# A change to a kernel

A Trainium2 kernel in raw Bass. Each change is traced through the code before it is run; then its result is given, and at the end why.

## The inputs

From the reference program:

~~~python
kernel_name = 'mk_vit_tower_cls_d1_tok_img256_r4_22a362'
~~~

The reference program's inputs, by name, type and shape:

~~~text
x: float32 [4, 64, 64, 64]
cls_tok: float32 [1, 1, 64]
L0_tok_conv1_w: float32 [16, 64]
L0_tok_conv1_b: float32 [16]
L0_tok_bn_gamma: float32 [16]
L0_tok_bn_beta: float32 [16]
L0_tok_bn_mean: float32 [16]
L0_tok_bn_var: float32 [16]
L0_tok_conv2_w: float32 [9, 16]
L0_tok_conv2_b: float32 [9]
L0_attn_fwd_log_real: float32 [64]
L0_attn_fwd_imag: float32 [64]
L0_attn_fwd_log_Delta: float32 [64]
L0_attn_fwd_B_real: float32 [64, 64]
L0_attn_fwd_B_imag: float32 [64, 64]
L0_attn_fwd_C_real: float32 [64, 64]
L0_attn_fwd_C_imag: float32 [64, 64]
L0_attn_fwd_D: float32 [64]
L0_attn_bwd_log_real: float32 [64]
L0_attn_bwd_imag: float32 [64]
L0_attn_bwd_log_Delta: float32 [64]
L0_attn_bwd_B_real: float32 [64, 64]
L0_attn_bwd_B_imag: float32 [64, 64]
L0_attn_bwd_C_real: float32 [64, 64]
L0_attn_bwd_C_imag: float32 [64, 64]
L0_attn_bwd_D: float32 [64]
L0_ffn_W1: float32 [64, 256]
L0_ffn_b1: float32 [256]
L0_ffn_Wg: float32 [256, 8]
L0_ffn_bg: float32 [8]
L0_ffn_Wd: float32 [8, 256, 64]
L0_ffn_bd: float32 [8, 64]
~~~

## The kernel

This version passes the check below. Parts that the changes do not touch are left out, as marked.

~~~python
from contextlib import ExitStack
import numpy as np
import concourse.bass as bass
from concourse import mybir
ALU = mybir.AluOpType
ACT = mybir.ActivationFunctionType
AX = mybir.AxisListType
F32 = mybir.dt.float32
F32R = mybir.dt.float32r
B, C, HW = 4, 64, 64
CR, TAPS = 16, 9
F = HW
NS = 64
HID, EX = 256, 8
PAIRS = C * HW // 2
CH = 512
NCH = B * PAIRS // CH
TILES = CH // 128
# ... lines 19 to 24 left out
class Tower:
    def __init__(self, nc, ctx, arrays, out):
# ... lines 27 to 29 left out
        self.W1, self.b1, self.Wg, self.bg, self.Wd, self.bd = arrays[26:]
        self.out = out
        def sb(name, shape, dt=F32):
            return ctx.enter_context(nc.sbuf_tensor(name, shape, dt))
        self.hT = sb("hT", [128, B, 2, QUADS])
        self.hC = sb("hC", [128, B])
        self.ident = sb("ident", [128, 128])
        self.center = sb("center", [128, 128])
        self.W1d = sb("W1d", [128, HID])
# ... lines 39 to 45 stand in the diff
        def sb(name, shape, dt=F32):
            return ctx.enter_context(nc.sbuf_tensor(name, shape, dt))
        self.uC = sb("uC", [128, B])
        self.mean2 = sb("mean2", [128, 2])
        self.LV = [sb(f"LV{n}", [128, 11, 128], F32R) for n in range(2)]
        self.N = [sb(f"N{n}", [128, 2, 2, 5, F], F32R) for n in range(2)]
        self.KI = [sb(f"KI{n}", [128, 2, 2, 2, F], F32R) for n in range(2)]
        self.decay = sb("decay", [128, 2])
# ... lines 54 to 56 left out
class Matrices:
    def __init__(self, nc, ctx):
        def sb(name, shape):
            return ctx.enter_context(nc.sbuf_tensor("m_" + name, shape, F32))
# ... lines 61 to 66 left out
        self.S = sb("S", [128, 40, 2])
# ... lines 68 to 73 left out
        self.ffn_in = ctx.enter_context(nc.semaphore("ffn_in"))
# ... lines 75 to 90 left out
def setup(nc, g, m):
    with ExitStack() as ctx:
        def sb(name, shape, dt=F32):
            return ctx.enter_context(nc.sbuf_tensor("s0_" + name, shape, dt))
        def ps(name, shape):
            return ctx.enter_context(nc.psum_tensor("p0_" + name, shape, F32))
        def sem(name):
            return ctx.enter_context(nc.semaphore("s0_" + name))
        rows = sb("rows", [8, 2, NS])
# ... lines 100 to 112 left out
        pS = ps("S", [128, 4, 2])
# ... lines 114 to 128 left out
        img, raw, S = m.img, m.raw, m.S
        with nc.Block() as block:
# ... lines 131 to 135 left out
            def _(v):
# ... lines 137 to 147 left out
                def copy(o, a):
                    link(vec.tensor_copy(o, a))
# ... lines 150 to 160 left out
                copy(spread6[:], g.ident[0:CR, 0:CR].unsqueeze(1).broadcast_to([CR, 6, CR]))
                link(vec.tensor_reduce(own[0:96], g.ident[0:96, 0:96].rearrange("p (r i o) -> p i r o", r=3, i=2),
                                       AX.XY, ALU.add))
                copy(g.center[:], g.ident[:])
                for h in range(2):
                    s = slice(64 * h, 64 * h + 64)
                    ts(g.center[s, s], g.ident[s, s], -1.0 / F, None, ALU.add)
                v.wait_ge(conv_in, 16 * 8)
                copy(w1d[:], w1o[:].unsqueeze(1).broadcast_to([CR, 2, C]))
                copy(wkd[:, 0:6 * CR].rearrange("k (r o) -> k r o", r=6), wk[:, 0:CR].unsqueeze(1).broadcast_to([TAPS, 6, CR]))
                copy(wkd[:, 6 * CR:], wk[:, CR:].broadcast_to([TAPS, 2]))
                count("conv_laid")
                v.wait_ge(ssm_in, 16 * 8)
                copy(rows[:, 1, :], rows[:, 0, :])
                count("ssm_laid")
                v.wait_ge(w_spread, 1)
                copy(m.ysc[:, 0:5], pN[:])
                cb, ga, be, mu, va = (m.ysc[:, n:n + 1] for n in range(5))
                ts(m.ysc[:, 5:6], va, BN_EPS, None, ALU.add)
                count("bnvar")
                copy(w2[:], pB[:])
                for b2 in range(2):
                    r = slice(C * b2, C * b2 + C)
                    copy(m.conv1L[r, :, CR * b2:CR * b2 + CR], pA[r, :].unsqueeze(1).broadcast_to([C, 3, CR]))
                copy(w2p[:, 0, :], w2[:])
                tt(w2p[:, 1, :], w2[:], w2p[:, 0, :], ALU.subtract)
                copy(w2s[:], w2p[:, 0, :])
                copy(w2s[32:64], w2p[32:64, 1, :])
                b2 = slice(3 * 2 * CR, YROWS)
                ts(w2s[b2], w2p[b2, 0, :], g.ident[b2, 96:97], None, ALU.mult)
                stt(w2s[b2], w2p[b2, 1, :], g.ident[b2, 97:98], w2s[b2], ALU.mult, ALU.add)
                for i in range(2):
                    ts(m.conv2L[:, :, C * i:C * i + C], w2s[:].unsqueeze(2).broadcast_to([YROWS, TAPS, C]),
                       own[:, i:i + 1], None, ALU.mult)
                v.wait_ge(sined, 1)
                link(vec.reciprocal(m.ysc[:, 7:8], m.ysc[:, 6:7]))
                tt(m.ysc[:, 6:7], ga, m.ysc[:, 7:8], ALU.mult)
                tt(m.ysc[:, 7:8], cb, mu, ALU.subtract)
                stt(m.ysc[:, 7:8], m.ysc[:, 7:8], m.ysc[:, 6:7], be, ALU.mult, ALU.add)
                s = lambda n: S[:, n, :]
                v.wait_ge(ssm_turned, 1)
                copy(raw[:], pS[:])
# ... lines 203 to 209 left out
                ts(s(5), s(3), 1.0 / (2 * np.pi), magic, ALU.mult, ALU.add)
                ts(s(6), s(5), -magic, None, ALU.add)
# ... lines 212 to 214 left out
                stt(s(7), s(6), -p1, s(3), ALU.mult, ALU.add)
                stt(s(7), s(6), -p2, s(7), ALU.mult, ALU.add)
                stt(s(7), s(6), -p3, s(7), ALU.mult, ALU.add)
# ... lines 218 to 223 left out
                tt(s(14), s(14), s(15), ALU.add)
                ts(s(14), s(14), 1e-12, None, ALU.max)
                link(vec.reciprocal(s(15), s(14)))
# ... lines 227 to 229 left out
                for d in range(2):
                    copy(Cin[:, d, 2, :], Cin[:, d, 0, :])
# ... lines 232 to 235 left out
                ts(s(10), s(10), -2.0, 1.0, ALU.mult, ALU.add)
                tt(s(11), s(4), s(10), ALU.mult)
                tt(s(12), s(4), s(8), ALU.mult)
                ts(s(18), s(11), -1.0, None, ALU.add)
                tt(s(19), s(16), s(18), ALU.mult)
                tt(s(20), s(17), s(12), ALU.mult)
                tt(s(19), s(19), s(20), ALU.subtract)
                tt(s(20), s(16), s(12), ALU.mult)
                tt(s(21), s(17), s(18), ALU.mult)
                tt(s(20), s(20), s(21), ALU.add)
# ... lines 246 to 252 left out
            def _(sp):
                def image(bp):
                    sp.dma_start(img[:, bp, HW:HW + HW * HW],
                                 g.x[2 * bp:2 * bp + 2].rearrange("b c h w -> (b c) (h w)")).then_inc(img_in, 16)
                sp.dma_start(w1o[:, :], g.conv1_w).then_inc(conv_in, 16)
                sp.dma_start(wk[:, 0:CR], g.conv2_w).then_inc(conv_in, 16)
                sp.dma_start(wk[:, CR:CR + 1], g.conv2_b.rearrange("(k a) -> k a", a=1)).then_inc(conv_in, 16)
                for n, v in enumerate((g.conv1_b, g.bn_gamma, g.bn_beta, g.bn_mean, g.bn_var)):
                    sp.dma_start(bn5[:, n:n + 1], v.rearrange("(p a) -> p a", a=1)).then_inc(conv_in, 16)
                image(0)
                for d, (_, _, _, _, _, Cr, Ci, _) in enumerate((g.ssm_f, g.ssm_b)):
                    sp.dma_start(Cin[:, d, 0, :], Cr).then_inc(c_in, 16)
                    sp.dma_start(Cin[:, d, 1, :], Ci).then_inc(c_in, 16)
                image(1)
                sp.wait_ge(img_in, 32)
            @block.gpsimd
            def _(pool):
# ... lines 270 to 273 left out
                nc.gpsimd.iota(g.rank[:], pattern=[[-1, EX]], base=EX, channel_multiplier=0,
# ... lines 275 to 277 left out
                nc.gpsimd.memset(g.bd8[:], 0.0)
# ... lines 279 to 284 left out
            def _(act):
                dirs = (g.ssm_f, g.ssm_b)
                for n, at in enumerate((0, 1, 2, 7)):
                    for d in range(2):
                        act.dma_start(rows[2 * n + d:2 * n + d + 1, 0, :], dirs[d][at].rearrange("(a p) -> a p", a=1)).then_inc(ssm_in, 16)
# ... lines 290 to 300 left out
            def _(pe):
# ... lines 302 to 307 left out
                nc.tensor.transpose(pS[:].rearrange("p n d -> p (n d)"), rows[:].rearrange("n r s -> n (r s)"),
# ... lines 309 to 318 left out
def state_matrices(nc, pool, g, m, sem):
    S, turn, M = m.S, m.turn, m.M
# ... lines 321 to 330 left out
    def square(to, z):
# ... lines 332 to 334 left out
        gp.tensor_tensor(s(33), s(30), s(31), ALU.subtract)
        gp.tensor_scalar(s(35), s(32), 2.0, None, ALU.mult)
        tt(s(34), s(30), s(31), ALU.add)
        ts(s(34), s(34), -1.0, 2.0, ALU.mult, ALU.add)
# ... lines 339 to 348 left out
    for k in range(QUADS.bit_length() - 1):
        n = 2 ** k
        for d in range(2):
# ... lines 352 to 354 left out
            gp.tensor_tensor(g.tab[:, d, 0, n:2 * n], half[0][:, 0], half[1][:, 1], ALU.subtract)
            tt(g.tab[:, d, 1, n:2 * n], half[0][:, 1], half[1][:, 0], ALU.add)
    turned, kept = m.by_im, m.by_re
    def times(o, a, re, im, sign):
        gp.tensor_scalar(turned[:], a, im, None, ALU.mult)
        ts(kept[:], a, re)
        gp.tensor_tensor(o[:, 0], kept[:, 0], turned[:, 1], ALU.subtract if sign > 0 else ALU.add)
        tt(o[:, 1], kept[:, 1], turned[:, 0], ALU.add if sign > 0 else ALU.subtract)
    pool.wait_ge(m.b_in, 16 * 8)
    for d in range(2):
        ts(m.Bm[64:128, d, 1, :], m.Bm[64:128, d, 1, :], -1.0)
    for d in range(2):
        col = lambda n: S[:, n, d:d + 1]
        at = lambda e: M[:, d, :, slot_m(d, e), :]
        times(at(0), m.Bm[:, d], col(19), col(20), 1)
        for e in range(4):
            times(at(e + 1), at(e), col(11), col(12), 1)
        gp.tensor_copy(m.M0[:, d], at(0)[:, 0:1].broadcast_to([128, 2, F]))
# ... lines 373 to 379 stand in the diff
        sp.dma_start(m.Bm[64:128, d, 0, :], Bi).then_inc(m.b_in, 16)
        sp.dma_start(m.Bm[0:64, d, 1, :], Bi).then_inc(m.b_in, 16)
        sp.dma_start(m.Bm[64:128, d, 1, :], Br).then_inc(m.b_in, 16)
    for par in range(2):
        sp.dma_start(g.W1d[F * par:F * par + F, :], g.W1).then_inc(m.ffn_in, 16)
    sp.dma_start(g.hC[0:F, 0:1], g.cls_tok.rearrange("a b f -> f (a b)")).then_inc(m.ffn_in, 16)
    sp.dma_start(g.b1c[:], g.b1.rearrange("(h p) -> p h", p=128), allow_slow_non_contiguous=True).then_inc(m.ffn_in, 16)
    sp.dma_start(g.WgT[:], g.Wg.rearrange("(h p) e -> p h e", p=128)).then_inc(m.ffn_in, 16)
    for h in range(2):
# ... lines 389 to 396 stand in the diff
        def ps(name, shape):
            return ctx.enter_context(nc.psum_tensor("mat_" + name, shape, F32))
        K0 = ctx.enter_context(nc.sbuf_tensor("mat_K0", [128, 2, F], F32))
        pT = [ps(f"T{i}", [128, 4, 128]) for i in range(3)]
        pK = ps("K", [128, 2, 4, F])
        turned = ctx.enter_context(nc.semaphore("mat_turned"))
        k_made = ctx.enter_context(nc.semaphore("mat_k_made"))
        step = ctx.enter_context(nc.semaphore("mat_step"))
        highs = ctx.enter_context(nc.semaphore("mat_highs"))
        with nc.Block() as block:
            @block.tensor
            def _(pe):
# ... lines 409 to 413 left out
                for n, (d, which, slot) in enumerate(LV_PLAN):
                    last = nc.tensor.transpose(pT[n // 4][:, n % 4, :], m.M[:, d, which, slot:slot + 2, :], g.ident[:])
# ... lines 416 to 418 left out
            def _(act):
                nc.scalar.copy(g.N[0][:], m.N[:]).then_inc(highs, 1)
                for n in range(3):
                    k = 4 if n < 2 else 3
                    act.wait_ge(turned, n + 1)
                    nc.scalar.copy(g.LV[0][:, 4 * n:4 * n + k, :], pT[n][:, 0:k, :]).then_inc(highs, 1)
            @block.vector
            def _(v):
                lo, hi = slice(0, 64), slice(64, 128)
                power = lambda d, k: pK[:, d, k if d == FWD else 3 - k, :]
                v.wait_ge(k_made, 1)
                for d in range(2):
                    for r in (lo, hi):
                        last = nc.vector.scalar_tensor_tensor(out=K0[r, d, :], in0=g.ident[r, r], scalar=m.raw[r, 3, d:d + 1],
                                                              in1=power(d, 0)[r], op0=ALU.mult, op1=ALU.add)
# ... lines 434 to 443 left out
                for d in range(2):
                    for r, which, j, k in plans[d]:
                        nc.vector.tensor_tensor(g.KI[1][r, d, which, j, :], value(d, r, k), g.KI[0][r, d, which, j, :],
                                                ALU.subtract)
                for n in range(3):
                    k = 4 if n < 2 else 3
                    v.wait_ge(highs, n + 2)
                    nc.vector.tensor_tensor(g.LV[1][:, 4 * n:4 * n + k, :], pT[n][:, 0:k, :], g.LV[0][:, 4 * n:4 * n + k, :],
                                            ALU.subtract)
            @block.gpsimd
            def _(pool):
                nc.gpsimd.tensor_copy(g.hC[0:F, 1:B], g.hC[0:F, 0:1].broadcast_to([F, B - 1]))
                pool.wait_ge(highs, 1)
                nc.gpsimd.tensor_tensor(g.N[1][:], m.N[:], g.N[0][:], ALU.subtract)
# ... lines 458 to 461 left out
def involution(nc, g, m):
# ... lines 463 to 466 left out
    with ExitStack() as ctx:
        def sem(name):
            return ctx.enter_context(nc.semaphore("inv_" + name))
# ... lines 470 to 495 left out
        with nc.Block() as block:
# ... lines 497 to 533 left out
            def _(act):
                act.wait_ge(onesrow, 1)
                def relu(bp, hc, u):
# ... lines 537 to 540 left out
                    nc.scalar.activation(yf[:], pY[:], ACT.Relu, bias=m.ysc[:, 7:8], scale=m.ysc[:, 6:7])
                    if bp > 0 or not (isinstance(hc, int) and hc < 2):
                        act.wait_ge(weighed, (n - 1) * TAPS)
                    nc.scalar.activation(ysb[u][0:3 * 2 * CR, :], pY[:], ACT.Relu, bias=m.ysc[:, 7:8],
                                         scale=m.ysc[:, 6:7]).then_inc(relued, 1)
                def body(bp, hc, u, following):
# ... lines 547 to 552 left out
                    for r in range(2):
                        last = nc.scalar.copy(dst[:, r, 2 * bp:2 * bp + 2, :, bass.ds(2 * hc, 2)], src[:, r])
# ... lines 555 to 559 left out
            def _(v):
# ... lines 561 to 568 left out
                def part(bp, hc, u):
                    v.wait_ge(relued, bp * CPI + hc + 1)
                    low = slice(2 * 2 * CR, 3 * 2 * CR)
                    nc.vector.tensor_tensor(ysb[u][low], yf[low], ysb[u][low], ALU.subtract).then_inc(parted, 1)
                def body(bp, hc, u, following):
                    n = bp * CPI + hc
                    for k in range(TAPS):
# ... lines 576 to 581 left out
                        rows = m.img[:, bp, bass.ds(hc * CH + (1 + dh) * HW, CH)].rearrange("p (r w) -> p r w", w=HW)
                        nc.vector.tensor_tensor(prod[:, k, :, lo:hi], pW[k % NW][:, :, lo:hi],
                                                rows[:, :, lo + dw:hi + dw], ALU.mult).then_inc(filtered, 1)
# ... lines 585 to 591 left out
            def _(sp):
                load_rest(sp, g, m)
def layer_norm(nc, g):
    NP, W = NCH // 2, 2 * 8 + 2
    with ExitStack() as ctx:
        def sem(name):
            return ctx.enter_context(nc.semaphore(f"ln_{name}"))
        def sb(name, shape):
            return ctx.enter_context(nc.sbuf_tensor(f"ln_{name}", shape, F32))
        def ps(name, shape):
            return ctx.enter_context(nc.psum_tensor(f"ln_p{name}", shape, F32))
        uflat = sb("u", [128, NCH * CH])
# ... lines 604 to 617 left out
        picked = sem("picked")
# ... lines 619 to 637 left out
        def make_low(eng, engine, n):
            eng.wait_ge(high_made, n + 1)
            cols = slice(n * CH, n * CH + CH)
            engine.tensor_tensor(low_flat[:, cols], uflat[:, cols], high_flat[:, cols], ALU.subtract)
        def at_least(i, n):
            return not isinstance(i, int) or i >= n
        with nc.Block() as block:
            @block.tensor
            def _(pe):
# ... lines 647 to 651 left out
                def spreads(i):
                    for n in range(2):
                        pe.wait_ge(picked, 2 * i + n + 1)
# ... lines 655 to 684 left out
            def _(act):
                def squares(i, n):
# ... lines 687 to 689 left out
                    nc.scalar.copy(uflat[:, bass.ds((2 * i + n) * CH, CH)], pM[n][:])
# ... lines 691 to 694 left out
                def high(i):
                    for n in range(2):
                        act.wait_ge(scaled, 2 * i + n + 1)
                        cols = bass.ds((2 * i + n) * CH, CH)
                        nc.scalar.copy(high_flat[:, cols], uflat[:, cols]).then_inc(high_made, 1)
# ... lines 700 to 708 left out
                nc.scalar.copy(g.uC[:], pX[:])
# ... lines 710 to 712 left out
            def _(v):
                def keep(i):
                    v.wait_ge(summed, 2 * i + 2)
                    if isinstance(i, int) and i == 0:
                        nc.vector.memset(var[:, W - 2:W], 1.0).then_inc(beside_set, 1)
                        v.wait_ge(beside_set, 1)
                        nc.vector.tensor_scalar(var[0:B, W - 2:W], pV[0:B, W - 2:W], LN_EPS, None, ALU.add)
                    nc.vector.tensor_scalar(var[:, 0:W - 2], pV[:, 0:W - 2], LN_EPS, None, ALU.add).then_inc(kept, 1)
                def factors(i):
                    k = STEPS * i
                    v.wait_ge(rooted, i + 1)
                    nc.vector.reciprocal(guess[:], root[:]).then_inc(newton, 1)
# ... lines 725 to 729 left out
                    nc.vector.tensor_scalar(corr[:], corr[:], -0.5, 1.5, ALU.mult, ALU.add).then_inc(newton, 1)
# ... lines 731 to 737 left out
                def pick(i):
# ... lines 739 to 741 left out
                    for n in range(2):
                        nc.vector.tensor_copy(st[n][:].rearrange("p j (r f) -> p (j r) f", r=2),
                                              factor[:, 8 * n:8 * n + 8].unsqueeze(2).broadcast_to([128, 8, F])).then_inc(picked, 1)
# ... lines 745 to 755 left out
                nc.vector.tensor_copy(st_cls[:].rearrange("p (r f) -> p r f", r=2),
                                      factor[0:B, W - 2:W].unsqueeze(2).broadcast_to([B, 2, F])).then_inc(cls_made, 1)
                v.wait_ge(cls_made, 4)
                nc.vector.tensor_tensor(g.uC[:], pX[:], g.uC[:], ALU.mult)
                for n in range(NCH - LAST, NCH):
                    make_low(v, nc.vector, n)
            @block.gpsimd
            def _(pool):
                for n in range(NCH - LAST):
                    make_low(pool, nc.gpsimd, n)
def state_space(nc, g):
# ... lines 767 to 769 left out
    with ExitStack() as ctx:
        def sem(name):
            return ctx.enter_context(nc.semaphore("ssm_" + name))
        def sb(name, shape):
            return ctx.enter_context(nc.sbuf_tensor("ssm_" + name, shape, F32))
# ... lines 775 to 812 left out
        with nc.Block() as block:
# ... lines 814 to 883 left out
            def _(v):
# ... lines 885 to 889 left out
                def step(b, s, n0):
# ... lines 891 to 898 left out
                    nc.vector.tensor_tensor(r[:, 0, :], r[:, 0, :], r[:, 1, :], ALU.add).then_inc(turned, 1)
                    v.wait_ge(turned, n + 1)
                    initial = 0.0 if h == 0 else z[(s - 1) % 2][:, CH - 1:CH]
                    nc.vector.tensor_tensor_scan(zz[:], g.decay[:, d:d + 1].broadcast_to([128, CH]), r[:, 0, :], initial,
                                                 ALU.mult, ALU.add).then_inc(scanned, 1)
# ... lines 904 to 909 left out
                    for t in range(2):
                        last = nc.vector.tensor_tensor(after(zP[t][1], d, h), back[t][:], after(zP[t][0], d, h), ALU.subtract)
                    last.then_inc(stated, 1)
                v.wait_ge(cls_g, 2)
                nc.vector.tensor_tensor(zP[0][1][:, FWD, 0:1], pY[0][:, 0:1], zP[0][0][:, FWD, 0:1], ALU.subtract).then_inc(start, 1)
# ... lines 915 to 921 left out
            def _(act):
                act.wait_ge(cls_y, 1)
                nc.scalar.copy(zP[0][0][:, FWD, 0:1], pY[0][:, 0:1]).then_inc(cls_g, 1)
                nc.scalar.activation(act_c[:, 0:1], pY[1][0:F, 0:1], ACT.Gelu).then_inc(cls_g, 1)
                def high(b, s):
                    act.wait_ge(backed, b * STEPS + s + 1)
                    for t in range(2):
                        last = nc.scalar.copy(after(zP[t][0], *ORDER[s]), back[t][:])
# ... lines 930 to 954 left out
            def _(pool):
                pool.wait_ge(cls_g, 2)
                nc.gpsimd.tensor_tensor(g.hC[0:F, :], g.hC[0:F, :], act_c[:, 0:1].broadcast_to([F, B]), ALU.add).then_inc(cls_a, 1)
                pool.wait_ge(cls_a, 1)
                def batch(b):
                    for n in range(YPB):
                        pool.wait_ge(gelued, b * YPB + n + 1)
                        if n < YPB - 1:
# ... lines 963 to 966 left out
                            nc.gpsimd.tensor_tensor(t, t, act_y[n % 4][:], ALU.add).then_inc(summed, 1)
                        else:
                            c = g.hC[0:F, bass.ds(b, 1)]
                            nc.gpsimd.tensor_tensor(c, c, act_c[:, 1:2], ALU.add).then_inc(summed, 1)
                for b in range(B):
                    batch(b)
def experts(nc, g):
    ITEMS = NCH + 1
    AHEAD = 4
    NH = 6
    TPI = 2 * TILES
    TPB = 4
    NB = TPI // TPB
    GATE = 11
    with ExitStack() as ctx:
        def sem(name):
            return ctx.enter_context(nc.semaphore("ex_" + name))
        def sb(name, shape, dt=F32):
            return ctx.enter_context(nc.sbuf_tensor("ex_" + name, shape, dt))
        def ps(name, shape):
            return ctx.enter_context(nc.psum_tensor("ex_p" + name, shape, F32))
        pH = [ps(f"H{n}", [128, CH]) for n in range(2)]
        pE = [ps(f"E{n}", [128, EX, F]) for n in range(3)]
        pXU = ps("XU", [128, CH])
# ... lines 991 to 997 stand in the diff
        WdP = [sb(f"WdP{n}", [128, 2, EX * F], F32R) for n in range(2)]
        hs = [sb(f"hs{n}", [128, TPI, F]) for n in range(NH)]
        sq = sb("sq", [128, 2, TPI, F])
        stat = [sb(f"stat{n}", [128, 2, TPI]) for n in range(2)]
        half = sb("half", [128, TPI])
        fac = [sb(f"fac{n}", [128, 4, TPI]) for n in range(2)]
        xn = sb("xn", [128, TPI, F])
        u = [[sb(f"u{n}{t}", [128, CH], F32R) for t in range(2)] for n in range(2)]
# ... lines 1006 to 1013 stand in the diff
        ms = [sb(f"ms{n}", [128, TPB, EX * F]) for n in range(NB)]
        s4 = sb("s4", [128, TPB, 4 * F])
# ... lines 1016 to 1021 stand in the diff
        turned_in, rested, summed, squared = sem("turned_in"), sem("rested"), sem("summed"), sem("squared")
        newton, factored, normed = sem("newton"), sem("factored"), sem("normed")
# ... lines 1024 to 1035 stand in the diff
        def is_cls(i):
            return i == NCH
        def cols(i):
            return B if is_cls(i) else CH
        def rows(i):
            return B if is_cls(i) else 128
        def columns(i):
            return 1 if is_cls(i) else TILES
        def groups(i):
            return 2 * columns(i)
        def tiles(i):
            return 1 if is_cls(i) else TPI
        def batches(i):
            return 1 if is_cls(i) else NB
        with nc.Block() as block:
            @block.tensor
            def _(pe):
                def turn_in(i):
# ... lines 1054 to 1057 left out
                    for j in range(columns(i)):
                        src = g.hC[:] if is_cls(i) else hflat[:, i * CH + 128 * j:i * CH + 128 * j + 128]
                        last = nc.tensor.transpose(pXU[0:rows(i), 128 * j:128 * j + 128], src, g.ident[:])
                    last.then_inc(turned_in, 1)
                def turn_out(i):
                    pe.wait_ge(normed, i + 1)
                    pe.wait_ge(rested, min(i + 2, ITEMS))
                    P = rows(i)
# ... lines 1066 to 1069 left out
                def hide(i, h):
# ... lines 1071 to 1073 left out
                    for value, weight in PARTS:
                        for par in range(2):
                            r = slice(F * par, F * par + F)
                            last = nc.tensor.matmul(pH[par][:, 0:cols(i)], W1P[weight][r, 128 * h:128 * h + 128],
                                                    u[i % 2][value][r, 0:cols(i)],
                                                    start=((value, weight) == PARTS[0]), stop=((value, weight) == PARTS[-1]))
                            if (value, weight) == PARTS[-1]:
                                last.then_inc(hidden, 1)
                def judge(i):
                    pe.wait_ge(parted, 4 * i + 4)
# ... lines 1084 to 1090 stand in the diff
                            for par in range(2):
                                last = nc.tensor.matmul(pGR[0:4 * EX, 0:cols(i)], WgP[:, value, par, h, :],
                                                        hid[i % 2][value][:, h, par, 0:cols(i)], start=(n == 0), stop=(n == 7))
                                n += 1
                    last.then_inc(judged, 1)
                def gates(i):
                    pe.wait_ge(leveled, i + 1)
                    if i >= 1:
                        pe.wait_ge(gate_kept, i)
                    for j in range(columns(i)):
                        last = nc.tensor.transpose(pL[0:rows(i), 32 * j:32 * j + 32], level[:, 128 * j:128 * j + rows(i)],
# ... lines 1102 to 1110 stand in the diff
                    j, par = t // 2, t % 2
                    if n == 0:
                        pe.wait_ge(wd_parted, 1)
                    if n >= 3:
                        pe.wait_ge(chosen, n - 2)
                    P = rows(i)
                    k = 0
                    for h in range(2):
                        for value, weight in PARTS:
                            last = nc.tensor.matmul(pE[n % 3][0:P].rearrange("p e f -> p (e f)"),
                                                    hid[i % 2][value][:, h, par, 128 * j:128 * j + P], WdP[weight][:, h, :],
                                                    start=(k == 0), stop=(k == 5))
                            k += 1
                    last.then_inc(spoke, 1)
                def add_bias(i):
# ... lines 1126 to 1136 stand in the diff
                    if more:
                        hide(i + 1, 0)
                    for t in range(min(now, 2)):
                        speak(i, t)
                    if more:
                        hide(i + 1, 1)
                    if now > 2:
                        speak(i, 2)
# ... lines 1145 to 1167 left out
                for i in range(1 - AHEAD, ITEMS):
                    window(i)
            @block.scalar
            def _(act):
                def gelu(i, h):
                    if i >= 2:
                        act.wait_ge(spoke, TPI * (i - 1))
                    if i >= 1:
                        act.wait_ge(parted, 4 * (i - 1) + 2 * h + 2)
                    for par in range(2):
                        act.wait_ge(hidden, 4 * i + 2 * h + par + 1)
                        for o in (hidf, hid[i % 2][0]):
                            last = nc.scalar.activation(o[:, h, par, 0:cols(i)], pH[par][:, 0:cols(i)], ACT.Gelu,
                                                        bias=g.b1c[:, h:h + 1])
                        last.then_inc(gelued, 1)
                def keep_gate(i):
# ... lines 1184 to 1191 stand in the diff
                        act.wait_ge(hidden, 4 * (i - 1))
                    nc.scalar.copy(u[i % 2][0][:, 0:cols(i)], pXU[:, 0:cols(i)]).then_inc(u_high, 1)
                def squares(i):
                    act.wait_ge(summed, i + 1)
                    if i >= 2:
                        act.wait_ge(factored, i - 1)
                    P = rows(i)
                    for t in range(groups(i)):
                        last = nc.scalar.activation(sq[0:P, i % 2, t, :], hs[i % NH][0:P, t, :], ACT.Square, scale=float(F),
                                                    bias=stat[i % 2][0:P, 0, t:t + 1], accum_out=stat[i % 2][0:P, 1, t:t + 1])
                    last.then_inc(squared, 1)
                def add_bg(i):
# ... lines 1204 to 1206 left out
                    nc.scalar.activation(level[:, 0:cols(i)], pGR[0:4 * EX, 0:cols(i)], ACT.Identity,
                                         bias=g.bgc[:, 0:1]).then_inc(leveled, 1)
                def tanh(i):
                    act.wait_ge(dv, GATE * i + 3)
                    P, T = rows(i), groups(i)
                    nc.scalar.activation(gl[0:P, 2, 0:T], gl[0:P, 0, 0:T], ACT.Tanh, scale=0.5).then_inc(tanhed, 1)
                def rest(i):
# ... lines 1214 to 1216 left out
                    P, n = rows(i), 128 * columns(i)
                    nc.scalar.copy(hs[i % NH][0:P, 0:groups(i), :].rearrange("p t f -> p (t f)"), pXU[0:P, 0:n]).then_inc(rested, 1)
                act.wait_ge(w1_made, 1)
                nc.scalar.copy(W1P[0][:], pH[0][:, 0:HID]).then_inc(w1_made, 1)
                rest(0)
                for i in range(1 - AHEAD, ITEMS):
                    if there(i + 1):
                        gelu(i + 1, 0)
                        gelu(i + 1, 1)
                    if there(i):
                        keep_gate(i)
                    if there(i + 2):
                        high(i + 2)
                    if there(i + 3):
                        squares(i + 3)
                    if there(i + 1):
                        add_bg(i + 1)
# ... lines 1234 to 1239 stand in the diff
                    n = TPI * i + t
                    b = NB * i + t // TPB
                    P = rows(i)
                    v.wait_ge(spoke, n + 1)
                    if t == 0:
                        v.wait_ge(dv, GATE * (i + 1))
                    if t % TPB == 0 and b >= NB:
                        v.wait_ge(halved, b - NB + 1)
                    nc.vector.tensor_tensor(ms[b % NB][0:P, t % TPB, :].rearrange("p (e f) -> p e f", e=EX), pE[n % 3][0:P],
                                            gate[i % 2][0:P, t, :].unsqueeze(2).broadcast_to([P, EX, F]), ALU.mult).then_inc(chosen, 1)
                def part(i, h, par):
                    v.wait_ge(gelued, 4 * i + 2 * h + par + 1)
                    c = slice(0, cols(i))
                    nc.vector.tensor_tensor(hid[i % 2][1][:, h, par, c], hidf[:, h, par, c], hid[i % 2][0][:, h, par, c],
                                            ALU.subtract).then_inc(parted, 1)
                def minus_sum(i):
                    v.wait_ge(rested, i + 1)
                    P, T = rows(i), groups(i)
                    if i >= 2:
                        v.wait_ge(squared, i - 1)
                    nc.vector.tensor_reduce(stat[i % 2][0:P, 0, 0:T], hs[i % NH][0:P, 0:T, :], AX.X, ALU.add,
                                            negate=True).then_inc(summed, 1)
                def low(i):
                    v.wait_ge(u_high, i + 1)
                    c = slice(0, cols(i))
                    nc.vector.tensor_tensor(u[i % 2][1][:, c], pXU[:, c], u[i % 2][0][:, c], ALU.subtract).then_inc(u_made, 1)
                def normalise(i):
                    P, T = rows(i), groups(i)
# ... lines 1268 to 1270 left out
                    nc.vector.tensor_tensor(xn[0:P, 0:T, :], hs[i % NH][0:P, 0:T, :], fac[i % 2][0:P, 3, 0:T].unsqueeze(2).broadcast_to([P, T, F]),
                                            ALU.mult).then_inc(normed, 1)
                def choose_best(i):
                    P, T = rows(i), groups(i)
                    G = lambda n: gl[0:P, n, 0:T, :]
                    s = lambda n: gs[0:P, n, 0:T]
                    wide = lambda a: a.unsqueeze(2).broadcast_to([P, T, EX])
                    base = GATE * i
                    v.wait_ge(gated, i + 1)
                    logits = pL[0:P, 0:32 * columns(i)].rearrange("p (t v e) -> p t e v", v=2, e=EX)
                    nc.vector.tensor_reduce(G(3), logits, AX.X, ALU.add).then_inc(dv, 1)
                    v.wait_ge(dv, base + 1)
                    nc.vector.tensor_reduce(s(0), G(3), AX.X, ALU.max).then_inc(dv, 1)
                    v.wait_ge(dv, base + 2)
                    nc.vector.tensor_tensor(G(0), G(3), wide(s(0)), ALU.subtract).then_inc(dv, 1)
                    v.wait_ge(dv, base + 3)
                    nc.vector.scalar_tensor_tensor(out=G(1), in0=G(0), scalar=0.0, in1=g.rank[0:P, :].unsqueeze(1).broadcast_to([P, T, EX]),
                                                   op0=ALU.is_ge, op1=ALU.mult).then_inc(dv, 1)
# ... lines 1289 to 1295 stand in the diff
                    s = lambda n: gs[0:P, n, 0:T]
                    base = GATE * i
                    v.wait_ge(tanhed, i + 1)
                    v.wait_ge(dv, base + 6)
                    nc.vector.tensor_scalar(G(4), G(2), -0.5, 0.5, ALU.mult, ALU.add).then_inc(dv, 1)
                    v.wait_ge(dv, base + 7)
                    nc.vector.reciprocal(inverse[0:P, 0:T, 0:EX], G(4)).then_inc(dv, 1)
# ... lines 1303 to 1327 stand in the diff
                        multiply(i, 1)
                    if more:
                        part(i + 1, 0, 1)
                    if there(i + 3):
                        minus_sum(i + 3)
                    if now > 2:
                        multiply(i, 2)
                    if more:
# ... lines 1336 to 1339 left out
                    if there(i - 1):
# ... lines 1341 to 1343 left out
                    if there(i + 2):
# ... lines 1345 to 1352 left out
                        weigh_best(i + 1)
                    if now > 7:
                        multiply(i, 7)
                    if there(i + 3):
                        normalise(i + 3)
                nc.vector.memset(inverse[:, :, EX:], -float(EX)).then_inc(consts, 1)
                v.wait_ge(consts, 1)
                v.wait_ge(w1_made, 2)
# ... lines 1361 to 1366 stand in the diff
                def factor(i):
                    P, T = rows(i), groups(i)
                    var, guess, corr, out = (fac[i % 2][0:P, n, 0:T] for n in range(4))
                    pool.wait_ge(squared, i + 1)
                    if i >= 2:
                        pool.wait_ge(normed, i - 1)
                    nc.gpsimd.tensor_scalar(var, stat[i % 2][0:P, 1, 0:T], 1.0 / F ** 3, LN_EPS, ALU.mult, ALU.add).then_inc(newton, 1)
                    pool.wait_ge(newton, 5 * i + 1)
                    nc.gpsimd.tensor_tensor(guess, var, half[0:P, 0:T], ALU.pow).then_inc(newton, 1)
# ... lines 1376 to 1380 left out
                    nc.gpsimd.tensor_scalar(corr, corr, -0.5, 1.5, ALU.mult, ALU.add).then_inc(newton, 1)
                    pool.wait_ge(newton, 5 * i + 5)
                    nc.gpsimd.tensor_tensor(out, guess, corr, ALU.mult).then_inc(factored, 1)
                def tree(i, k):
                    b = NB * i + k
                    T = 1 if is_cls(i) else TPB
                    P = rows(i)
                    first = TPB * k
                    pool.wait_ge(chosen, TPI * i + first + T)
                    m = ms[b % NB][0:P, 0:T]
                    nc.gpsimd.tensor_tensor(s4[0:P, 0:T], m[:, :, 0:4 * F], m[:, :, 4 * F:], ALU.add).then_inc(halved, 1)
                    pool.wait_ge(halved, b + 1)
                    nc.gpsimd.tensor_tensor(s2[0:P, 0:T], s4[0:P, 0:T, 0:2 * F], s4[0:P, 0:T, 2 * F:], ALU.add).then_inc(quartered, 1)
                    pool.wait_ge(quartered, b + 1)
                    nc.gpsimd.tensor_tensor(s1[0:P, 0:T], s2[0:P, 0:T, 0:F], s2[0:P, 0:T, F:], ALU.add).then_inc(eighthed, 1)
                    pool.wait_ge(eighthed, b + 1)
                    pool.wait_ge(rested, i + 1)
                    if i >= 2:
                        pool.wait_ge(finished, i - 1)
                    nc.gpsimd.tensor_tensor(picked[i % 2][0:P, first:first + T], s1[0:P, 0:T], hs[i % NH][0:P, first:first + T],
                                            ALU.add).then_inc(reduced, 1)
# ... lines 1402 to 1404 left out
                nc.gpsimd.tensor_copy(Wgh[:], g.WgT[:]).then_inc(wg_high, 1)
                pool.wait_ge(wg_high, 1)
                for par in range(2):
                    for value in range(2):
                        nc.gpsimd.tensor_copy(WgP[:, value, par, :, 16 * par:16 * par + EX], g.WgT[:])
                    last = nc.gpsimd.tensor_tensor(WgP[:, 0, par, :, 16 * par + EX:16 * par + 2 * EX], g.WgT[:], Wgh[:], ALU.subtract)
                last.then_inc(wg_parted, 1)
                Wd = g.WdT[:].rearrange("p h e f -> p h (e f)")
                nc.gpsimd.tensor_copy(WdP[0][:], Wd).then_inc(wg_high, 1)
                pool.wait_ge(wg_high, 2)
                nc.gpsimd.tensor_tensor(WdP[1][:], Wd, WdP[0][:], ALU.subtract).then_inc(wd_parted, 1)
                for i in range(1 - AHEAD, ITEMS):
                    now = batches(i) if there(i) else 0
                    for k in range((now + 1) // 2):
                        tree(i, k)
                    if there(i + 3):
                        factor(i + 3)
                    for k in range((now + 1) // 2, now):
                        tree(i, k)
            @block.sync
            def _(sp):
                rows_out = g.out[:, 1:, :].rearrange("b (h j p q r) c -> b q h p j (r c)", h=2, j=TILES, p=128, q=2, r=2)
                for i in range(NCH):
                    sp.wait_ge(finished, i + 1)
                    sp.dma_start(rows_out[i // 4, i % 4 // 2, i % 2],
                                 res[i % 2][:].rearrange("p (j r) c -> p j (r c)", r=2)).then_inc(stored[i % 2], 16)
                sp.wait_ge(finished, ITEMS)
                sp.dma_start(g.out[:, 0, :], res[NCH % 2][0:B, 0, :]).then_inc(cls_stored, 16)
                sp.wait_ge(cls_stored, 16)
                for n in range(2):
                    sp.wait_ge(stored[n], 16 * NCH // 2)
SSM_NAMES = ["log_real", "imag", "log_Delta", "B_real", "B_imag", "C_real", "C_imag", "D"]
_INS = (["x", "cls_tok"]
        + ["L0_tok_" + n for n in ("conv1_w", "conv1_b", "bn_gamma", "bn_beta", "bn_mean", "bn_var", "conv2_w", "conv2_b")]
        + ["L0_attn_fwd_" + n for n in SSM_NAMES] + ["L0_attn_bwd_" + n for n in SSM_NAMES]
        + ["L0_ffn_" + n for n in ("W1", "b1", "Wg", "bg", "Wd", "bd")])
# ... lines 1441 to 1454 left out
~~~

## The check

Each version is built for the chip and then run in the instruction-level simulator with its race detector on. The run must end, and the outputs must be finite and agree with the reference within bounds. A version can fail by a data race, a semaphore race, a deadlock, NaN or inf, wrong values, a read of memory that it has not written, or a refusal by the build. The simulator fills memory that was never written with NaN and refuses most reads of bytes that still belong to an earlier tile.

## Change 1, to the kernel above

~~~diff
--- before.py
+++ after.py
@@ -39,7 +39,7 @@
         self.b1c = sb("b1c", [128, 2])
         self.WgT = sb("WgT", [128, 2, EX])
         self.WdT = sb("WdT", [128, 2, EX, F])
-        self.bd8 = sb("bd8", [2 * TILES * EX, 2 * TILES, F])
+        self.bd8 = sb("bd8", [4 * TILES * EX, 2 * TILES, F])
         self.bgc = sb("bgc", [4 * EX, 1])
         self.rank = sb("rank", [128, EX])
     def add_states(self, nc, ctx):
@@ -373,7 +373,7 @@
         at = lambda k: m.N[:, :, d, slot_n(d, k), :]
         for k in range(4):
             times(at(k + 1), at(k), col(11), col(12), -1)
-FFN_LOADS = 17
+FFN_LOADS = 25
 def load_rest(sp, g, m):
     for d, (_, _, _, Br, Bi, _, _, _) in enumerate((g.ssm_f, g.ssm_b)):
         sp.dma_start(m.Bm[0:64, d, 0, :], Br).then_inc(m.b_in, 16)
@@ -389,8 +389,8 @@
         sp.dma_start(g.WdT[:, h], g.Wd[:, 128 * h:128 * h + 128, :].rearrange("e p f -> p e f")).then_inc(m.ffn_in, 16)
     for par in range(2):
         sp.dma_start(g.bgc[2 * EX * par:2 * EX * par + EX, :], g.bg.rearrange("(e a) -> e a", a=1)).then_inc(m.ffn_in, 16)
-    for t in range(2 * TILES):
-        sp.dma_start(g.bd8[EX * t:EX * t + EX, t, :], g.bd).then_inc(m.ffn_in, 16)
+    for t in range(4 * TILES):
+        sp.dma_start(g.bd8[EX * t:EX * t + EX, t % (2 * TILES), :], g.bd).then_inc(m.ffn_in, 16)
     sp.wait_ge(m.ffn_in, 16 * FFN_LOADS)
 def matrices(nc, g, m):
     with ExitStack() as ctx:
@@ -991,7 +991,7 @@
         pGR = ps("GR", [128, CH])
         pLT = ps("LT", [128, 4 * TILES * EX + 128])
         pL = pLT[:, 0:4 * TILES * EX]
-        pT = pLT[0:TPI * EX, 4 * TILES * EX:]
+        pT = pLT[:, 4 * TILES * EX:]
         W1P = [sb(f"W1P{n}", [128, HID], F32R) for n in range(2)]
         WgP = sb("WgP", [128, 2, 2, 2, 4 * EX], F32R)
         Wgh = sb("Wgh", [128, 2, EX], F32R)
@@ -1006,8 +1006,12 @@
         hidf = sb("hidf", [128, 2, 2, CH])
         hid = [[sb(f"hid{n}{t}", [128, 2, 2, CH], F32R) for t in range(2)] for n in range(2)]
         level = sb("level", [4 * EX, CH])
-        gT = sb("gT", [TPI * EX, 128])
+        gT = sb("gT", [128, 128], F32R)
+        bdP = sb("bdP", [128, TPI * F], F32R)
+        bdh = sb("bdh", [128, TPI * F], F32R)
         gl = sb("gl", [128, 5, TPI, EX])
+        hot = [sb(f"hot{n}", [128, 2, TPI, EX]) for n in range(2)]
+        best = [sb(f"best{n}", [128, TPI]) for n in range(2)]
         gate = [sb(f"gate{n}", [128, TPI, EX]) for n in range(2)]
         inverse = sb("inverse", [128, TPI, EX + 1])
         gs = sb("gs", [128, 4, TPI])
@@ -1016,6 +1020,7 @@
         s2 = sb("s2", [128, TPB, 2 * F])
         s1 = sb("s1", [128, TPB, F])
         picked = [sb(f"picked{n}", [128, TPI, F]) for n in range(2)]
+        bias = [sb(f"bias{n}", [128, TPI, F]) for n in range(2)]
         res = [sb(f"res{n}", [128, TPI, F]) for n in range(2)]
         w1_made, w1_parted, wg_parted, wd_parted, wg_high = (sem(n) for n in ("w1_made", "w1_parted", "wg_parted", "wd_parted", "wg_high"))
         consts, filled = sem("consts"), sem("filled")
@@ -1024,12 +1029,15 @@
         turned_out, u_high, u_made = sem("turned_out"), sem("u_high"), sem("u_made")
         hidden, gelued, parted = sem("hidden"), sem("gelued"), sem("parted")
         judged, leveled, gated, tanhed, dv = sem("judged"), sem("leveled"), sem("gated"), sem("tanhed"), sem("dv")
-        gate_turned, gate_kept, biased = sem("gate_turned"), sem("gate_kept"), sem("biased")
+        gate_turned, gate_kept, biased, bias_kept, bd_parted = (sem(n) for n in ("gate_turned", "gate_kept", "biased", "bias_kept", "bd_parted"))
+        bd_high = sem("bd_high")
         spoke, chosen = sem("spoke"), sem("chosen")
         halved, quartered, eighthed, reduced = sem("halved"), sem("quartered"), sem("eighthed"), sem("reduced")
         finished = sem("finished")
         stored = [sem(f"stored{n}") for n in range(2)]
         cls_stored = sem("cls_stored")
+        bd = g.bd8[:].rearrange("k t f -> k (t f)")
+        upper, lower = slice(0, TPI * EX), slice(TPI * EX, 2 * TPI * EX)
         hflat = g.hT[:].rearrange("p b r q -> p (b r q)")
         def there(i):
             return 0 <= i < ITEMS
@@ -1084,7 +1092,7 @@
                     if i == 0:
                         pe.wait_ge(wg_parted, 1)
                     if i >= 2:
-                        pe.wait_ge(finished, i - 1)
+                        pe.wait_ge(bias_kept, i - 1)
                     n = 0
                     for value in range(2):
                         for h in range(2):
@@ -1102,9 +1110,9 @@
                                                    g.ident[0:4 * EX, 0:4 * EX])
                     last.then_inc(gated, 1)
                 def turn_gate(i):
-                    pe.wait_ge(dv, GATE * (i + 1))
-                    P, G = rows(i), groups(i) * EX
-                    nc.tensor.transpose(pT[0:G, 0:P], gate[i % 2][0:P, 0:groups(i), :].rearrange("p t e -> p (t e)"),
+                    pe.wait_ge(dv, GATE * i + 6)
+                    P = rows(i)
+                    nc.tensor.transpose(pT[:, 0:P], hot[i % 2][0:P].rearrange("p v t e -> p (v t e)"),
                                         g.ident[0:P, 0:P]).then_inc(gate_turned, 1)
                 def speak(i, t):
                     n = TPI * i + t
@@ -1126,11 +1134,11 @@
                     pe.wait_ge(leveled, min(i + 2, ITEMS))
                     pe.wait_ge(gate_kept, i + 1)
                     if i >= 1:
-                        pe.wait_ge(finished, i)
-                    P, G = rows(i), groups(i)
-                    nc.tensor.matmul(pGR[0:P, 0:F * G], gT[0:EX * G, 0:P],
-                                     g.bd8[0:EX * G, 0:G, :].rearrange("k t f -> k (t f)"),
-                                     start=True, stop=True).then_inc(biased, 1)
+                        pe.wait_ge(bias_kept, i)
+                    else:
+                        pe.wait_ge(bd_parted, 1)
+                    P = rows(i)
+                    nc.tensor.matmul(pGR[0:P], gT[:, 0:P], bdP[:], start=True, stop=True).then_inc(biased, 1)
                 def window(i):
                     now = tiles(i) if there(i) else 0
                     more, later, last_in = there(i + 1), there(i + 2), there(i + 4)
@@ -1184,8 +1192,8 @@
                     act.wait_ge(gate_turned, i + 1)
                     if i >= 1:
                         act.wait_ge(biased, i)
-                    P, G = rows(i), groups(i) * EX
-                    nc.scalar.copy(gT[0:G, 0:P], pT[0:G, 0:P]).then_inc(gate_kept, 1)
+                    P = rows(i)
+                    nc.scalar.copy(gT[:, 0:P], pT[:, 0:P]).then_inc(gate_kept, 1)
                 def high(i):
                     act.wait_ge(turned_out, i + 1)
                     if i >= 2:
@@ -1234,6 +1242,9 @@
                         tanh(i + 1)
                     if there(i + 4):
                         rest(i + 4)
+                    if i == 1 - AHEAD:
+                        nc.scalar.copy(bdh[lower], bd[lower])
+                        nc.scalar.copy(bdP[upper], bd[upper]).then_inc(bd_high, 1)
             @block.vector
             def _(v):
                 def multiply(i, t):
@@ -1289,7 +1300,11 @@
                     v.wait_ge(dv, base + 4)
                     nc.vector.tensor_reduce(s(1), G(1), AX.X, ALU.max).then_inc(dv, 1)
                     v.wait_ge(dv, base + 5)
-                    nc.vector.tensor_tensor(G(1), G(1), wide(s(1)), ALU.is_equal).then_inc(dv, 1)
+                    if i >= 2:
+                        v.wait_ge(gate_turned, i - 1)
+                    both = lambda a: a.unsqueeze(1).broadcast_to([P, 2, T, EX])
+                    nc.vector.tensor_tensor(hot[i % 2][0:P, :, 0:T, :], both(G(1)),
+                                            s(1).unsqueeze(1).unsqueeze(3).broadcast_to([P, 2, T, EX]), ALU.is_equal).then_inc(dv, 1)
                 def weigh_best(i):
                     P, T = rows(i), groups(i)
                     G = lambda n: gl[0:P, n, 0:T, :]
@@ -1303,25 +1318,30 @@
                     v.wait_ge(dv, base + 8)
                     nc.vector.tensor_reduce(s(2), inverse[0:P, 0:T, :], AX.X, ALU.add).then_inc(dv, 1)
                     v.wait_ge(dv, base + 9)
-                    nc.vector.reciprocal(s(3), s(2)).then_inc(dv, 1)
+                    nc.vector.reciprocal(best[i % 2][0:P, 0:T], s(2)).then_inc(dv, 1)
                     v.wait_ge(dv, base + 10)
-                    if i >= 2:
-                        v.wait_ge(gate_turned, i - 1)
-                    nc.vector.tensor_tensor(gate[i % 2][0:P, 0:T, :], G(1), s(3).unsqueeze(2).broadcast_to([P, T, EX]),
-                                            ALU.mult).then_inc(dv, 1)
+                    nc.vector.tensor_tensor(gate[i % 2][0:P, 0:T, :], hot[i % 2][0:P, 0, 0:T, :],
+                                            best[i % 2][0:P, 0:T].unsqueeze(2).broadcast_to([P, T, EX]), ALU.mult).then_inc(dv, 1)
+                def keep_bias(i):
+                    v.wait_ge(biased, i + 1)
+                    P, T = rows(i), groups(i)
+                    nc.vector.tensor_tensor(bias[i % 2][0:P, 0:T, :], pGR[0:P, 0:F * T].rearrange("p (t f) -> p t f", f=F),
+                                            best[i % 2][0:P, 0:T].unsqueeze(2).broadcast_to([P, T, F]), ALU.mult).then_inc(bias_kept, 1)
                 def finish(i):
                     v.wait_ge(reduced, NB * i + batches(i))
-                    v.wait_ge(biased, i + 1)
+                    v.wait_ge(bias_kept, i + 1)
                     if i >= 2:
                         v.wait_ge(stored[i % 2], 16 * (i // 2))
                     P, T = rows(i), groups(i) // (2 if is_cls(i) else 1)
-                    nc.vector.tensor_tensor(res[i % 2][0:P, 0:T, :].rearrange("p t f -> p (t f)"), pGR[0:P, 0:F * T],
-                                            picked[i % 2][0:P, 0:T, :].rearrange("p t f -> p (t f)"), ALU.add).then_inc(finished, 1)
+                    nc.vector.tensor_tensor(res[i % 2][0:P, 0:T, :], bias[i % 2][0:P, 0:T, :], picked[i % 2][0:P, 0:T, :],
+                                            ALU.add).then_inc(finished, 1)
                 def window(i):
                     now = tiles(i) if there(i) else 0
                     more = there(i + 1)
                     if now:
                         multiply(i, 0)
+                    if there(i - 1):
+                        keep_bias(i - 1)
                     if more:
                         part(i + 1, 0, 0)
                     if now > 1:
@@ -1361,6 +1381,10 @@
                 nc.vector.tensor_tensor(W1P[1][:], pH[0][:, 0:HID], W1P[0][:], ALU.subtract).then_inc(w1_parted, 1)
                 for i in range(1 - AHEAD, ITEMS):
                     window(i)
+                    if i == 1 - AHEAD:
+                        v.wait_ge(bd_high, 1)
+                        nc.vector.tensor_tensor(bdP[lower], bd[lower], bdh[lower], ALU.subtract).then_inc(bd_parted, 1)
+                keep_bias(NCH)
                 finish(NCH)
             @block.gpsimd
             def _(pool):
~~~

### Trace

1. The hunks in order.
- `bd8` grows from 64 to 128 partitions.
- `FFN_LOADS` goes from 17 to 25, and the `bd8` load loop from 8 to 16 trips, with `t % 8` as slot.
- `pT` becomes all 128 partitions of the `pLT` columns.
- `gT` becomes [128,128] F32R. New tiles are `bdP`, `bdh`, `hot[2]`, `best[2]` and `bias[2]`.
- New semaphores are `bias_kept`, `bd_parted` and `bd_high`. New names are `bd`, `upper`, `lower`.
- PE: `judge` waits `bias_kept`, `turn_gate` reads `hot` at dv 11i+6, and `add_bias` uses K=128 against `bdP`.
- ACT: `keep_gate` copies 128 partitions, and two `bd` copies follow window -3.
- DVE: `hot` is written in `choose_best`, `best` in `weigh_best`; `keep_bias` is new, `finish` reads `bias`, and a `bdP[lower]` subtraction follows window -3.

2. Counts. TILES = 512/128 = 4, TPI = 8, EX = 8, NCH = 4·2048/512 = 16, ITEMS = 17. Loads rise by 8, and 17+8 = 25 matches `FFN_LOADS`. Trip t=0 writes rows 0..7 slot 0; t=8 writes rows 64..71 slot 0; t=15 writes rows 120..127 slot 7. The zeros elsewhere come from `nc.gpsimd.memset(g.bd8[:], 0.0)`, which takes the new shape, in the setup block before the involution block's `load_rest`. `sp.wait_ge(m.ffn_in, 16 * FFN_LOADS)` closes the loads. Both halves are block diagonal.

3. `bdP`. ACT writes `bdh[lower]` (partitions 64..127) and then `bdP[upper]` with the `bd_high` increment. Is the first copy covered by the second's increment? The Trainium skill's TensorE page calls ACT strict FIFO, but that is issue order. The unchanged `gelu` relies on the last activation's increment in the same way (`last.then_inc(gelued, 1)` covers `hidf`, written one instruction earlier and read by `part`), so completion of in-order ACT work is what both rest on. DVE waits `bd_high` 1 and writes `bdP[lower]`; its two SBUF inputs both start at partition 64, so the quadrants agree. PE waits `bd_parted` 1 in `add_bias(0)`; later items follow on the same queue. All 128 partitions have been written by then.

4. Can DVE stall at `v.wait_ge(bd_high, 1)` after window -3? ACT reaches the copies after `squares(0)` and `rest(1)`. `squares(0)` needs `minus_sum(0)`, which is in DVE window -3. `rest(1)` needs `turn_in(1)`; some of its waits are left out. The next other user of `pXU` is `turn_out(0)`, which itself waits `rested` 2, so `rest(1)` comes before it and before `low(0)`. DVE's `normalise(0)` needs `factor(0)`, which needs `squared` 1 from that same ACT window. No printed line makes ACT need DVE's window -2. No cycle.

5. `hot`. Item i writes [P,2,T,8] at dv 11i+6. Operands: `both(G(1))` has steps (0, 8, 1) in three free dims; `s(1)` has steps (0, 1, 0). The skill's DVE operand page gives tensor_tensor three 3-D patterns, and the SBUF page keeps the partition count outside the step/num pairs, so three free dims fit. The dv count per item is G(3), s(0), G(0), G(1), s(1), hot, G(4), inverse, s(2), best, gate = 11, which equals GATE.
Overwriting `hot[i%2]` in `choose_best(i)`: PE's transpose of item i-2 is covered by `gate_turned` ≥ i-1. The DVE read in `weigh_best(i-2)` raised dv to 11(i-1), below the 11i+5 already waited.
`gate` lost its `gate_turned` wait, but PE no longer reads `gate`. Its remaining reader, `multiply`, is on DVE, ahead in the queue, and DVE's own wait for `dv` base+10 before the write covers it.

6. The class item, i=16: P=4, T=2. `hot[0]` is written for t 0..1, but the transpose reads all 128 columns of partitions 0..3. Is t 2..7 unwritten? Item 14 wrote `hot[0]` on all 128 partitions and all 8 t, with 0 or 1. The stale entries reach `gT` rows of t ≥ 2, and `bdP` is zero there in columns of t 0..1. `keep_bias(16)` reads columns 0..127 only, so the stale flags do not enter. `finish(16)` takes T=1 from `bias[0]`, written with T=2.

7. The `pLT` bank. `pLT` is 256 fp32, or 1 KiB, one bank. `turn_gate(i)` now starts earlier, at dv 11i+6. Could DVE still be reading `pL`? Its only printed read is dv 11i+1, complete by then. Could ACT still be reading `pT` of item i-1? `gates(i)` waited `gate_kept` i before `gated` i+1, and dv 11i+6 follows `gated`. `gates(i+1)` waits `gate_kept` i+1, after item i's ACT read. The bank has one user at a time.

8. The `pGR` bank. Its users go `judge(i+1)`, `add_bg(i+1)`, `add_bias(i)`, `keep_bias(i)`, `judge(i+2)`. `add_bias(i)` waits `leveled` i+2. `keep_bias(i)` waits `biased` i+1. `judge(i+2)` waits `bias_kept` i+1, meaning items 0..i are kept. At the end, `leveled` is capped at 17 and `keep_bias(16)` follows the loop. `finish` no longer touches PSUM. The new reader takes over the whole protection.

9. Deadlock from moving the bias read early: DVE window i runs `multiply(i,0)`, then `keep_bias(i-1)`, which blocks until `add_bias(i-1)`. Where PE calls `add_bias` is left out. The PE loop has nothing after `window(i)`, and the last window is 16, so `add_bias(16)` must lie in window 16; the general call is thus `add_bias(i)` in window i, as far as printed lines show. Then `add_bias(i-1)` precedes `speak(i,0)` on PE, and `multiply(i,0)` already waited for `spoke` of that. For i=1: `add_bias(0)` needs `leveled` 2, `gate_kept` 1 and `bd_parted` 1, all from windows 0 or earlier. For i=16, `keep_bias(15)` is the same. `judge(i+1)` in window i needs `part(i+1,1,1)`, behind `keep_bias(i-1)`, which needs only work that PE issued earlier. No cycle closes.

10. `best` and `bias`. `weigh_best(i+1)` in window i overwrites `best[(i-1)%2]`, later in the queue than `keep_bias(i-1)` and behind DVE's wait for `dv` base+9, which covers that read. The read after write of `best` sits behind `dv` base+10, waited on by DVE itself. `bias[i%2]` is written in window i+1 and was last read by `finish(i-2)`, which its index and the tail call put in an earlier window; `finish(i)` waits `bias_kept` i+1. `finish` reads SBUF on both sides at partition 0.

11. Matmul legality and values. `gT[:, 0:P]` and `bdP` are both F32R, with K=128 and N=512 in one bank, the same operand kind as `speak`, including P=4 there. ACT's copy writes `gT` as F32R from 0/1 values, exact. Row order (v t e): rows 0..63 multiply the high part of bd, rows 64..127 the low part; their sum is bd, scaled by `best`. Before, gate = onehot·(1/s) was multiplied by bd; the product is the same. `keep_gate(i)` waits `biased` i before rewriting `gT`.

12. Space: about 2048+2048+1024+64+4096 = 9.3 KB per partition is added; `bd8` and `gT` keep their per-partition size. The experts tiles printed come to about 116 KB before this; the rest of the total cannot be formed, since which outer tiles live on is left out. Three semaphores are added.

13. Weighing: no fault follows from the printed lines. The riskiest new access is `keep_bias` reading `pGR` between two PE writers, closed by `pe.wait_ge(bias_kept, i - 1)` in `judge` and `v.wait_ge(biased, i + 1)`. What remains is the unseen place of the `add_bias` call and the unseen space total. The forecast is a pass.

Verdict before the run: it passes the check (chance of passing: 87 in 100).

### Result

The version passed the check. It also gave the right result on a Trainium2 chip.

## Why change 1 passed

A near version failed with a data race:

~~~text
RaceCondition: Serialization hazard (Pool instruction with Q7 core 4 reading SBUF partitions 64-79 then Pool instruction with Q7 core 0 reading SBUF partitions 64-79): the earlier instruction is Pool instruction #329 and engine Pool is only synchronized with Pool instructions through #328 when the current instruction issues; two Q7 cores both reading, or both writing, the same 16 SBUF partitions at the same time can corrupt data and hang the Pool engine (seen on trn2 hardware). Make the Pool engine wait for the earlier instruction's completion before it issues the current one.
Earlier instruction:
[cut]
~~~

From that version to this one:

~~~diff
--- before.py
+++ after.py
@@ -1031,4 +1031,5 @@
         judged, leveled, gated, tanhed, dv = sem("judged"), sem("leveled"), sem("gated"), sem("tanhed"), sem("dv")
         gate_turned, gate_kept, biased, bias_kept, bd_parted = (sem(n) for n in ("gate_turned", "gate_kept", "biased", "bias_kept", "bd_parted"))
+        bd_high = sem("bd_high")
         spoke, chosen = sem("spoke"), sem("chosen")
         halved, quartered, eighthed, reduced = sem("halved"), sem("quartered"), sem("eighthed"), sem("reduced")
@@ -1036,4 +1037,6 @@
         stored = [sem(f"stored{n}") for n in range(2)]
         cls_stored = sem("cls_stored")
+        bd = g.bd8[:].rearrange("k t f -> k (t f)")
+        upper, lower = slice(0, TPI * EX), slice(TPI * EX, 2 * TPI * EX)
         hflat = g.hT[:].rearrange("p b r q -> p (b r q)")
         def there(i):
@@ -1240,4 +1243,7 @@
                     if there(i + 4):
                         rest(i + 4)
+                    if i == 1 - AHEAD:
+                        nc.scalar.copy(bdh[lower], bd[lower])
+                        nc.scalar.copy(bdP[upper], bd[upper]).then_inc(bd_high, 1)
             @block.vector
             def _(v):
@@ -1376,4 +1382,7 @@
                 for i in range(1 - AHEAD, ITEMS):
                     window(i)
+                    if i == 1 - AHEAD:
+                        v.wait_ge(bd_high, 1)
+                        nc.vector.tensor_tensor(bdP[lower], bd[lower], bdh[lower], ALU.subtract).then_inc(bd_parted, 1)
                 keep_bias(NCH)
                 finish(NCH)
@@ -1429,10 +1438,4 @@
                 pool.wait_ge(wg_high, 2)
                 nc.gpsimd.tensor_tensor(WdP[1][:], Wd, WdP[0][:], ALU.subtract).then_inc(wd_parted, 1)
-                bd = g.bd8[:].rearrange("k t f -> k (t f)")
-                lower = slice(TPI * EX, 2 * TPI * EX)
-                nc.gpsimd.tensor_copy(bdP[0:TPI * EX], bd[0:TPI * EX])
-                nc.gpsimd.tensor_copy(bdh[lower], bd[lower]).then_inc(wg_high, 1)
-                pool.wait_ge(wg_high, 3)
-                nc.gpsimd.tensor_tensor(bdP[lower], bd[lower], bdh[lower], ALU.subtract).then_inc(bd_parted, 1)
                 for i in range(1 - AHEAD, ITEMS):
                     now = batches(i) if there(i) else 0
~~~

The fragile place is the split of `bd` into `bdP`: its second half starts at partition 64. The near version did it on Pool, after the 128-partition `nc.gpsimd.tensor_tensor(WdP[1][:], Wd, WdP[0][:], ALU.subtract)`, which nothing there waited for. The message names Q7 core 4, then core 0, reading partitions 64-79, the earlier instruction #329 unsynchronised. The printed part of the message names no lines, but the near version's waits leave one pair with core 4 first and core 0 second at the split: that subtract, the first Pool instruction after `pool.wait_ge(wg_high, 2)`, and `nc.gpsimd.tensor_copy(bdh[lower], bd[lower])`, since the later subtract on `lower` waits for `wg_high` 3. Cores count from the operand's start, so core 0 serves partition 64 in the copy and core 4 in the subtract; the copy of `bdP[0:TPI * EX]` between them stays on partitions 0 to 63. The deciding rule, from the message: two Q7 cores must not read the same 16 partitions at once without a wait.

The passing version has no Pool instruction in the split. ACT makes `bdh[lower]` and `bdP[upper]`; after `v.wait_ge(bd_high, 1)` DVE makes `bdP[lower]`, both inputs starting at partition 64. `pe.wait_ge(bd_parted, 1)` guards the first matmul. The other delicate spot, `pGR`, is held by `v.wait_ge(biased, i + 1)` and `pe.wait_ge(bias_kept, i - 1)`. The run on the chip also gave the right result.

The trace in hindsight. The forecast was right. Steps 3 and 8 decided it: the `bdP` handover and the `pGR` order. The counts hold: 11 `dv` increments, 25 loads, 9280 bytes added, 115840 bytes of earlier experts tiles. Step 9 guessed the window of `add_bias`, and step 4 rested partly on the left-out waits of `rest` and `turn_in`; step 12 left the space total open. The result settles what hung on them, though not the window itself: the build had space and no deadlock occurred. The trace never asked why the split sits on ACT and DVE, so the Pool core hazard went unmentioned.

To carry over. When an operand split works on a slice that starts at partition 64, check whether it runs on Pool; after a full-width Pool instruction that reads, or writes, the same partitions as it does, it needs a wait or an explicit drain that covers that instruction's completion, since a different Q7 core serves them.
